# Weight split moved to the Pool engine, expert output matmuls re-placed on the tensor engine, y evacuated in two halves, and image loads brought forward in the prologue

A Trainium2 kernel in raw Bass, reviewed for correctness before it was run.

## The reference

~~~python
import numpy as np
import jax
import jax.numpy as jnp
def _softmax(x, axis=-1):
    return jax.nn.softmax(x, axis=axis)
def _gelu(x):
    return jax.nn.gelu(x, approximate=True)
def _silu(x):
    return jax.nn.silu(x)
def _sigmoid(x):
    return jax.nn.sigmoid(x)
def _layernorm(x, axis=-1, eps=1e-05):
    m = jnp.mean(x, axis=axis, keepdims=True)
    v = jnp.var(x, axis=axis, keepdims=True)
    return (x - m) / jnp.sqrt(v + eps)
def _scatter_add(tgt, idx, src, axis=0):
    return tgt.at[idx].add(src)
def _segment_sum(src, seg, n):
    return jax.ops.segment_sum(src, seg, n)
kernel_name = 'mk_vit_tower_cls_d1_tok_img512_r4_650008'
def setup_inputs(seed: int=0):
    np.random.seed(seed)
    _w = jnp.asarray
    def _rec_inputs():
        import jax
        import jax.numpy as jnp
        _rk = jax.random.key(seed)
        x = -0.000356955 + 1 * jax.random.normal(jax.random.fold_in(_rk, 1), (64, 3, 224, 224), jnp.float32)
        cls_tok = 0.02 * jax.random.normal(jax.random.fold_in(_rk, 5), (1, 1, 128), jnp.float32)
        return (x, cls_tok)
    x, cls_tok = _rec_inputs()
    def _L0_tok_setup():
        import jax, jax.numpy as jnp
        import numpy as np
        P = 16
        SHIFT = P // 2
        EPS = 1e-05
        def _shift2d(img, dy, dx):
            H, W = (img.shape[2], img.shape[3])
            pad = ((0, 0), (0, 0), (max(dy, 0), max(-dy, 0)), (max(dx, 0), max(-dx, 0)))
            z = jnp.pad(img, pad)
            return z[:, :, max(-dy, 0):max(-dy, 0) + H, max(-dx, 0):max(-dx, 0) + W]
        def _patchify(img):
            B, C, H, W = img.shape
            nH, nW = (H // P, W // P)
            t = img.reshape(B, C, nH, P, nW, P).transpose(0, 2, 4, 1, 3, 5)
            return t.reshape(B, nH * nW, C * P * P)
        key = jax.random.key(seed)
        ks = jax.random.split(key, 8)
        B, C, H, Wd = (128, 3, 224, 224)
        embed_dim = 128
        d_main = embed_dim // 2
        d_shift = embed_dim // 8
        fan_in = C * P * P
        std = 0.02
        x = jax.random.normal(ks[0], (B, C, H, Wd), dtype=jnp.float32)
        W_main = jax.random.normal(ks[1], (d_main, fan_in), dtype=jnp.float32) * std
        b_main = jnp.zeros((d_main,), dtype=jnp.float32)
        W_sx = jax.random.normal(ks[2], (d_shift, fan_in), dtype=jnp.float32) * std
        b_sx = jnp.zeros((d_shift,), dtype=jnp.float32)
        W_sy = jax.random.normal(ks[3], (d_shift, fan_in), dtype=jnp.float32) * std
        b_sy = jnp.zeros((d_shift,), dtype=jnp.float32)
        ln_g = jnp.ones((embed_dim,), dtype=jnp.float32)
        ln_b = jnp.zeros((embed_dim,), dtype=jnp.float32)
        return {'x': x, 'W_main': W_main, 'b_main': b_main, 'W_sx': W_sx, 'b_sx': b_sx, 'W_sy': W_sy, 'b_sy': b_sy, 'ln_g': ln_g, 'ln_b': ln_b}
    _L0_tok_all = _L0_tok_setup()
    _L0_tok_in = {k: v for k, v in _L0_tok_all.items() if k in ('W_main', 'b_main', 'W_sx', 'b_sx', 'W_sy', 'b_sy', 'ln_g', 'ln_b')}
    del _L0_tok_all
    def _L0_attn_setup():
        import jax, jax.numpy as jnp
        import numpy as np
        DIM = 128
        NUM_HEADS = 8
        HEAD_DIM = DIM // NUM_HEADS
        SCALE = HEAD_DIM ** (-0.5)
        key = jax.random.key(seed)
        k_x, k_qkv, k_proj, k_pb = jax.random.split(key, 4)
        x = jax.random.normal(k_x, (2, 1024, DIM), dtype=jnp.float32)
        w_qkv = jax.random.normal(k_qkv, (3 * DIM, DIM), dtype=jnp.float32) * DIM ** (-0.5)
        w_proj = jax.random.normal(k_proj, (DIM, DIM), dtype=jnp.float32) * DIM ** (-0.5)
        b_proj = jax.random.normal(k_pb, (DIM,), dtype=jnp.float32) * 0.01
        return {'x': x, 'w_qkv': w_qkv, 'w_proj': w_proj, 'b_proj': b_proj}
    _L0_attn_all = _L0_attn_setup()
    _L0_attn_in = {k: v for k, v in _L0_attn_all.items() if k in ('w_qkv', 'w_proj', 'b_proj')}
    del _L0_attn_all
    def _L0_ffn_setup():
        import jax, jax.numpy as jnp
        import numpy as np
        TOP_K = 6
        CAP_FACTOR = 2.0
        key = jax.random.key(seed)
        ks = jax.random.split(key, 9)
        B, S, D, F, E, SH = (4, 512, 128, 64, 64, 2)
        return {'x': jax.random.normal(ks[0], (B, S, D), jnp.float32), 'router_w': jax.random.normal(ks[1], (E, D), jnp.float32) * 0.02, 'bias': jnp.zeros((E,), jnp.float32), 'shared_w_gate': jax.random.normal(ks[2], (SH, F, D), jnp.float32) * 0.02, 'shared_w_up': jax.random.normal(ks[3], (SH, F, D), jnp.float32) * 0.02, 'shared_w_down': jax.random.normal(ks[4], (SH, D, F), jnp.float32) * 0.02, 'w_gate': jax.random.normal(ks[5], (E, F, D), jnp.float32) * 0.02, 'w_up': jax.random.normal(ks[6], (E, F, D), jnp.float32) * 0.02, 'w_down': jax.random.normal(ks[7], (E, D, F), jnp.float32) * 0.02}
    _L0_ffn_all = _L0_ffn_setup()
    _L0_ffn_in = {k: v for k, v in _L0_ffn_all.items() if k in ('router_w', 'bias', 'shared_w_gate', 'shared_w_up', 'shared_w_down', 'w_gate', 'w_up', 'w_down')}
    del _L0_ffn_all
    return {'x': x, 'cls_tok': cls_tok, 'L0_tok_W_main': _L0_tok_in['W_main'], 'L0_tok_b_main': _L0_tok_in['b_main'], 'L0_tok_W_sx': _L0_tok_in['W_sx'], 'L0_tok_b_sx': _L0_tok_in['b_sx'], 'L0_tok_W_sy': _L0_tok_in['W_sy'], 'L0_tok_b_sy': _L0_tok_in['b_sy'], 'L0_tok_ln_g': _L0_tok_in['ln_g'], 'L0_tok_ln_b': _L0_tok_in['ln_b'], 'L0_attn_w_qkv': _L0_attn_in['w_qkv'], 'L0_attn_w_proj': _L0_attn_in['w_proj'], 'L0_attn_b_proj': _L0_attn_in['b_proj'], 'L0_ffn_router_w': _L0_ffn_in['router_w'], 'L0_ffn_bias': _L0_ffn_in['bias'], 'L0_ffn_shared_w_gate': _L0_ffn_in['shared_w_gate'], 'L0_ffn_shared_w_up': _L0_ffn_in['shared_w_up'], 'L0_ffn_shared_w_down': _L0_ffn_in['shared_w_down'], 'L0_ffn_w_gate': _L0_ffn_in['w_gate'], 'L0_ffn_w_up': _L0_ffn_in['w_up'], 'L0_ffn_w_down': _L0_ffn_in['w_down']}
def reference(x, cls_tok, L0_tok_W_main, L0_tok_b_main, L0_tok_W_sx, L0_tok_b_sx, L0_tok_W_sy, L0_tok_b_sy, L0_tok_ln_g, L0_tok_ln_b, L0_attn_w_qkv, L0_attn_w_proj, L0_attn_b_proj, L0_ffn_router_w, L0_ffn_bias, L0_ffn_shared_w_gate, L0_ffn_shared_w_up, L0_ffn_shared_w_down, L0_ffn_w_gate, L0_ffn_w_up, L0_ffn_w_down):
    import jax
    import jax.numpy as jnp
    def _L0_tok_ref(x, W_main, b_main, W_sx, b_sx, W_sy, b_sy, ln_g, ln_b):
        import jax, jax.numpy as jnp
        import numpy as np
        P = 16
        SHIFT = P // 2
        EPS = 1e-05
        def _shift2d(img, dy, dx):
            H, W = (img.shape[2], img.shape[3])
            pad = ((0, 0), (0, 0), (max(dy, 0), max(-dy, 0)), (max(dx, 0), max(-dx, 0)))
            z = jnp.pad(img, pad)
            return z[:, :, max(-dy, 0):max(-dy, 0) + H, max(-dx, 0):max(-dx, 0) + W]
        def _patchify(img):
            B, C, H, W = img.shape
            nH, nW = (H // P, W // P)
            t = img.reshape(B, C, nH, P, nW, P).transpose(0, 2, 4, 1, 3, 5)
            return t.reshape(B, nH * nW, C * P * P)
        def proj(img, W, b):
            return jnp.einsum('bnf,of->bno', _patchify(img), W) + b
        main = proj(x, W_main, b_main)
        xl = proj(_shift2d(x, 0, -SHIFT), W_sx, b_sx)
        xr = proj(_shift2d(x, 0, SHIFT), W_sx, b_sx)
        yu = proj(_shift2d(x, -SHIFT, 0), W_sy, b_sy)
        yd = proj(_shift2d(x, SHIFT, 0), W_sy, b_sy)
        tok = jnp.concatenate([main, xl, xr, yu, yd], axis=-1)
        mu = jnp.mean(tok, axis=-1, keepdims=True)
        var = jnp.mean(jnp.square(tok - mu), axis=-1, keepdims=True)
        return (tok - mu) * jax.lax.rsqrt(var + EPS) * ln_g + ln_b
    def _L0_attn_ref(x, w_qkv, w_proj, b_proj):
        import jax, jax.numpy as jnp
        import numpy as np
        DIM = 128
        NUM_HEADS = 8
        HEAD_DIM = DIM // NUM_HEADS
        SCALE = HEAD_DIM ** (-0.5)
        B, N, D = x.shape
        H, Hd = (NUM_HEADS, HEAD_DIM)
        qkv = (x @ w_qkv.T).reshape(B, N, 3, H, Hd).transpose(2, 0, 3, 1, 4)
        q, k, v = (qkv[0], qkv[1], qkv[2])
        attn = jnp.einsum('bhqd,bhkd->bhqk', q, k) * SCALE
        attn = jax.nn.softmax(attn, axis=-1)
        out = jnp.einsum('bhqk,bhkd->bhqd', attn, v)
        out = out.transpose(0, 2, 1, 3).reshape(B, N, D)
        return out @ w_proj.T + b_proj
    def _L0_ffn_ref(x, router_w, bias, shared_w_gate, shared_w_up, shared_w_down, w_gate, w_up, w_down):
        import jax, jax.numpy as jnp
        import numpy as np
        TOP_K = 6
        CAP_FACTOR = 2.0
        B, S, D = x.shape
        E = router_w.shape[0]
        K = TOP_K
        N = B * S
        C = max(1, int(N * K * CAP_FACTOR / E))
        router_logits = jnp.einsum('bsd,ed->bse', x, router_w) + bias
        hg = jnp.einsum('bsd,efd->bsef', x, shared_w_gate)
        hu = jnp.einsum('bsd,efd->bsef', x, shared_w_up)
        shared_out = jnp.einsum('bsef,edf->bsd', jax.nn.silu(hg) * hu, shared_w_down)
        shared_out = shared_out / shared_w_gate.shape[0]
        router_probs = jax.nn.softmax(router_logits, axis=-1)
        topk_p, topk_i = jax.lax.top_k(router_probs, K)
        topk_p = topk_p / (jnp.sum(topk_p, axis=-1, keepdims=True) + 1e-09)
        x_flat = x.reshape(N, D)
        flat_e = topk_i.reshape(-1)
        flat_g = topk_p.reshape(-1)
        token_ids = jnp.repeat(jnp.arange(N), K)
        order = jnp.argsort(flat_e)
        se = flat_e[order]
        st = token_ids[order]
        sg = flat_g[order]
        M = se.shape[0]
        pos = jnp.arange(M)
        is_first = jnp.concatenate([jnp.ones((1,), bool), se[1:] != se[:-1]])
        group_starts = jax.lax.cummax(pos * is_first.astype(pos.dtype))
        slot = pos - group_starts
        valid = slot < C
        safe_slot = jnp.where(valid, slot, C)
        expert_in = jnp.zeros((E, C + 1, D), x.dtype).at[se, safe_slot].set(x_flat[st])
        expert_gate = jnp.zeros((E, C + 1), x.dtype).at[se, safe_slot].set(sg)
        expert_tok = jnp.full((E, C + 1), N, jnp.int32).at[se, safe_slot].set(st.astype(jnp.int32))
        expert_mask = jnp.zeros((E, C + 1), bool).at[se, safe_slot].set(valid)
        expert_in = expert_in[:, :C]
        expert_gate = expert_gate[:, :C]
        expert_tok = expert_tok[:, :C]
        expert_mask = expert_mask[:, :C]
        hg = jnp.einsum('ecd,efd->ecf', expert_in, w_gate)
        hu = jnp.einsum('ecd,efd->ecf', expert_in, w_up)
        expert_out = jnp.einsum('ecf,edf->ecd', jax.nn.silu(hg) * hu, w_down)
        fm = expert_mask.reshape(-1)
        dst = jnp.where(fm, expert_tok.reshape(-1), N)
        fg = jnp.where(fm, expert_gate.reshape(-1), jnp.zeros((), x.dtype))
        sparse = jax.ops.segment_sum(fg[:, None] * expert_out.reshape(-1, D), dst, num_segments=N + 1)[:N]
        return shared_out + sparse.reshape(B, S, D)
    h = _L0_tok_ref(x, L0_tok_W_main, L0_tok_b_main, L0_tok_W_sx, L0_tok_b_sx, L0_tok_W_sy, L0_tok_b_sy, L0_tok_ln_g, L0_tok_ln_b)
    h = jnp.concatenate([jnp.broadcast_to(cls_tok, (h.shape[0], 1, h.shape[2])), h], axis=1)
    h = h + _L0_attn_ref(_layernorm(h, axis=-1), L0_attn_w_qkv, L0_attn_w_proj, L0_attn_b_proj)
    h = h + _L0_ffn_ref(_layernorm(h, axis=-1), L0_ffn_router_w, L0_ffn_bias, L0_ffn_shared_w_gate, L0_ffn_shared_w_up, L0_ffn_shared_w_down, L0_ffn_w_gate, L0_ffn_w_up, L0_ffn_w_down)
    return h
_drawn_inputs = setup_inputs
def setup_inputs(seed=0):
    import zlib
    import numpy as np
    out = dict(_drawn_inputs(seed))
    spreads = {'L0_tok_b_main': (0.0, 0.1),
     'L0_tok_b_sx': (0.0, 0.1),
     'L0_tok_b_sy': (0.0, 0.1),
     'L0_tok_ln_g': (1.0, 0.2),
     'L0_tok_ln_b': (0.0, 0.1),
     'L0_ffn_bias': (0.0, 0.8)}
    factors = {'cls_tok': 3.266,
     'L0_attn_b_proj': 5.948,
     'L0_ffn_router_w': 8.0,
     'L0_ffn_shared_w_gate': 8.0,
     'L0_ffn_shared_w_up': 8.0,
     'L0_ffn_shared_w_down': 8.0,
     'L0_ffn_w_gate': 8.0,
     'L0_ffn_w_up': 8.0,
     'L0_ffn_w_down': 8.0}
    for name, (base, spread) in spreads.items():
        noise = np.random.default_rng([zlib.crc32(name.encode()), seed]).standard_normal(out[name].shape)
        drawn = base * np.exp(spread * noise) if base else spread * noise
        out[name] = jnp.asarray(drawn.astype(out[name].dtype))
    for name, factor in factors.items():
        out[name] = (out[name] * factor).astype(out[name].dtype)
    return out
~~~

## The kernel before

This version passed the check below.

Parts that the change does not touch are left out, as marked.

~~~python
from contextlib import ExitStack
import concourse.bass as bass
from concourse import mybir
F32 = mybir.dt.float32
F32R = mybir.dt.float32r
BF16 = mybir.dt.bfloat16
ALU = mybir.AluOpType
ACT = mybir.ActivationFunctionType
AX_X = mybir.AxisListType.X
D = 128
HEADS, HD = 8, 16
PS, HP = 16, 8
GRID = 14
NTOK = 1 + GRID * GRID
PAIR = 2 * NTOK
COLS = PAIR + 2
T = 99
START = [0, T, NTOK, NTOK + T]
WIDTH = [T, NTOK - T, T, NTOK - T]
EXPERTS, TOPK, F = 64, 6, 64
ROUTED = EXPERTS // 2
UNITS = ROUTED + 1
EPS = 1e-5
GATE_EPS = 1e-9
LOWEST = -104.0
FILLER = -1e30
CHOSEN = 1.0
CREDITS_Y = 2
ROUTE_STEPS = 12
CONV_AT = {0: 2, 1: 2, 2: 2, 3: 2}
BY_POOL = list(range(6, ROUTED))
HALVES = 16
STORE_AT, LOAD_AT = 8, 14
SLOTS = 8
def vit_layer(nc, x, conv_w, conv_b, masks, perm, ident, cls_tok, ln_g, ln_b, w_qk, w_v, w_p, b_proj,
              w_r, b_r, w_gate, w_up, w_down, before, out):
    B = x.shape[0]
    PAIRS = B // 2
    CAPACITY = float(max(1, int(B * NTOK * TOPK * 2.0 / EXPERTS)))
    with ExitStack() as ctx:
        def sb(name, shape, dt=F32):
            return ctx.enter_context(nc.sbuf_tensor(name, shape, dt))
        def sem(name):
            return ctx.enter_context(nc.semaphore(name))
        def sems(name, n):
            return [sem(f"{name}{i}") for i in range(n)]
        gate_ps = ctx.enter_context(nc.psum_tensor("gate_ps", [128, 2, 512], F32))
        up_ps = ctx.enter_context(nc.psum_tensor("up_ps", [128, 512], F32))
        y_ps = ctx.enter_context(nc.psum_tensor("y_ps", [128, 512], F32))
        A = ctx.enter_context(nc.psum_tensor("A", [128, 4, 512], F32))
        SCORES = A[0:T, 0:2, 0:PAIR].rearrange("p a (h k) -> p a h k", h=2)
# ... lines 52 to 66 left out
        half_neg = sb("half_neg", [T, 4])
        gate_hi = sb("gate_hi", [128, UNITS, 128], F32R)
        gate_lo = sb("gate_lo", [128, UNITS, 128], F32R)
        up_hi = sb("up_hi", [128, UNITS, 128], F32R)
        up_lo = sb("up_lo", [128, UNITS, 128], F32R)
        down_sb = sb("down_sb", [128, UNITS, 128])
        stage = down_sb[:].rearrange("p u m -> p (u m)")
        image = sb("image", [96, 2 * GRID, GRID * PS])
        raw = sb("raw", [128, COLS])
# ... lines 76 to 84 left out
        q_sb = sb("q_sb", [128, 2, COLS])
        k_sb = sb("k_sb", [128, 2, 4, PAIR])
        v_sb = sb("v_sb", [T, 4, HEADS, 32])
        negmax = sb("negmax", [T, 8, 4])
# ... lines 89 to 91 left out
        rwide = [xn, out_sb]
        prob = sb("prob", [T, 2, 4, NTOK + 1])
        probT = sb("probT", [T, 2, 2, 4, T])
        heads = sb("heads", [128, 2, COLS])
# ... lines 96 to 113 left out
        counts = sb("counts", [T, EXPERTS])
        share_sb = sb("share_sb", [EXPERTS, PAIR])
        spread = sb("spread", [128, SLOTS, PAIR])
        x_hi = sb("x_hi", [128, PAIR], F32R)
        x_lo = sb("x_lo", [128, PAIR], F32R)
        tanh = sb("tanh", [128, 2, PAIR])
        hidden = sb("hidden", [128, 3, PAIR])
        y_sb = heads[:, 0, :]
        consts_in = sem("consts_in")
        weights_in = sem("weights_in")
        stage_in = sem("stage_in")
        split_step = sem("split_step")
        presets = sem("presets")
        image_in = sem("image_in")
        conv_done = sem("conv_done")
        conv_read = sem("conv_read")
        raw_step = sem("raw_step")
# ... lines 131 to 170 left out
        rank_done = sem("rank_done")
        share_tok_ready = sem("share_tok_ready")
        share_t = sem("share_t")
        share_sb_ready = sem("share_sb_ready")
        spread_in = sems("spread_in", SLOTS)
        x_hi_ready = sem("x_hi_ready")
        x_lo_ready = sem("x_lo_ready")
        resid_copied = sem("resid_copied")
        gate_done = sem("gate_done")
        up_done = sem("up_done")
        tanh_done = sem("tanh_done")
        silu_done = sem("silu_done")
        gated_done = sem("gated_done")
        hidden_done = sem("hidden_done")
        y_done = sem("y_done")
        y_read = sem("y_read")
        y_t = sem("y_t")
        out_added = sem("out_added")
        out_stored = sem("out_stored")
        out_free = sem("out_free")
        NCONST = 17
        x_view = x.rearrange("(p b) c (t y) x -> p c y b t x", b=2, y=PS)
        out_view = out.rearrange("(p b) t d -> p t b d", b=2)
        IMAGE = 12 * 16
        FILLED = 2 * 16 * ROUTED // SLOTS
        STORED = 2 * 16
        def combo(c):
            return c // 4, c // 2 % 2, c % 2
        def hold(eng, sem_, value):
            eng.wait_ge(sem_, value)
            eng.nop(nofuse=True)
        block = ctx.enter_context(nc.Block())
        @block.sync
        def _(sp):
            for dst, src in ((conv_sb[:], conv_w.rearrange("p (a b) -> p a b", a=HP)),
# ... lines 206 to 208 left out
                             (wp_sb[:], w_p.rearrange("p (a b) -> p a b", a=2)), (wr_sb[:], w_r),
                             (before_f, before.rearrange("p (a b) -> p a b", a=2))):
                sp.dma_start(dst, src).then_inc(consts_in, 16)
            def load_part(p, n):
                g, c, b = n // 6, n // 2 % 3, n % 2
                w = GRID * PS - HP * g
                sp.dma_start(image[48 * g + 16 * c:48 * g + 16 * c + 16, GRID * b:GRID * (b + 1), 0:w],
                             x_view[p, c, :, b, :, HP * g:HP * g + w]).then_inc(image_in, 16)
            def load_image(p):
                for n in range(12):
                    load_part(p, n)
            load_image(0)
            for dst, src in ((lng_sb, ln_g), (lnb_sb, ln_b), (bproj_sb, b_proj), (brout_sb, b_r)):
                sp.dma_start(dst[:], src).then_inc(consts_in, 16)
            sp.dma_start(stage, w_gate).then_inc(stage_in, 16)
            sp.wait_ge(split_step, 2)
            sp.dma_start(stage, w_up).then_inc(stage_in, 16)
            sp.wait_ge(split_step, 4)
            sp.dma_start(stage, w_down).then_inc(weights_in, 16)
            for p in (1, 2):
                sp.wait_ge(conv_done, p)
                load_image(p)
            def store(p):
                sp.wait_ge(out_added, p + 1 + CREDITS_Y)
                for half in range(2):
                    w = WIDTH[half]
                    sp.dma_start(out_view[p, T * half:T * half + w],
                                 out_sb[0:w].rearrange("t (b h) d -> t h b d", h=2)[:, half]
                                 ).then_inc(out_stored, 16)
                sp.wait_ge(out_stored, STORED * (p + 1))
                sp.sem_inc(out_free, 1)
            def fill(k):
                for e in range(2):
                    sp.dma_start(spread[F * e:F * e + F, k % SLOTS, :],
                                 share_sb[2 * k + e:2 * k + e + 1, :].unsqueeze(1).to_broadcast([1, F, PAIR])
                                 ).then_inc(spread_in[k % SLOTS], 16)
            def serve(p, base, first, more):
                sp.wait_ge(share_sb_ready, p + 1)
                for k in range(ROUTED):
                    if k >= SLOTS:
                        sp.wait_ge(hidden_done, base + (k - SLOTS + 2))
                    elif not first:
                        sp.wait_ge(hidden_done, base + (k + ROUTED - SLOTS - UNITS + 2))
                    fill(k)
                    if k == STORE_AT and not first:
                        store(p - 1)
                    if k == LOAD_AT and more:
                        sp.wait_ge(conv_done, p + 3)
                    if LOAD_AT <= k < LOAD_AT + 12 and more:
                        load_part(p + 3, k - LOAD_AT)
            serve(0, 0, True, True)
            with sp.Fori(0, PAIRS - 4) as n:
                serve(sp.snap(n + 1), sp.snap((n + 1) * UNITS), False, True)
            for p in range(PAIRS - 3, PAIRS):
                serve(p, p * UNITS, False, False)
            store(PAIRS - 1)
        @block.tensor
        def _(pe):
            mm, tr = nc.tensor.matmul, nc.tensor.transpose
            ident_t = id_sb[0:T, 0:T]
            def conv(lo, hi):
                for px in range(lo, hi):
                    last = mm(A[:, 0, 0:2 * GRID * GRID].rearrange("p (t x) -> p t x", x=GRID),
                              conv_sb[:, px, :],
# ... lines 273 to 280 left out
            def scores(c, h):
                b, g, half = combo(c)
                j = 2 * b + half
                for r in (2 * h, 2 * h + 1):
                    last = mm(SCORES[:, h, r % 2], q_sb[:, g, START[j]:START[j] + T],
                              k_sb[:, g, r, NTOK * b:NTOK * (b + 1)], start=True, stop=True)
                last.then_inc(score_halves, 1)
            def transpose_probs(c, kt, lo, hi):
                for r in range(lo, hi):
                    last = tr(A[0:T, 2, T * r:T * (r + 1)], prob[:, c % 2, r, T * kt:T * kt + T], ident_t)
                if hi == 4:
                    last.then_inc(pt_done[kt][c], 1)
            def weigh_values(c):
# ... lines 294 to 301 left out
            def conv_part(u, pixels):
                if u in CONV_AT:
                    lo = sum(n for at, n in CONV_AT.items() if at < u)
                    if lo == 0:
                        pe.wait_ge(image_in, pixels)
                    last = conv(lo, lo + CONV_AT[u])
                    if lo + CONV_AT[u] == HP:
                        last.then_inc(conv_done, 1)
            def values(c, v):
                if c == 0:
                    pe.wait_ge(v_ready, v)
                pe.wait_ge(pt_ready[1][c], v)
                if c:
                    pe.wait_ge(pv_read[c - 1], v)
                weigh_values(c)
            def attention(u, v, halves, v_conv):
                if u == 0:
                    pe.wait_ge(raw_ready, v)
                    for j in range(4):
                        last = tr(A[0:T, 1, 128 * j:128 * j + 128], raw[:, START[j]:START[j] + T], perm_sb[:])
                    last.then_inc(raw_t, 1)
                if u == 5:
                    pe.wait_ge(xn1_ready, v)
                    pe.wait_ge(out_added, v)
                    tokens_to_features(A[:, 2, :], xn).then_inc(xn1_t, 1)
                if u in (6, 7):
                    if u == 6:
                        pe.wait_ge(xT1_ready, v)
                        if v_conv is not None:
                            pe.wait_ge(conv_read, v_conv)
                    for n in (2 * (u - 6), 2 * (u - 6) + 1):
                        mm(A[:, (3 + n) % 4, 0:PAIR], wqk_sb[:, n, :], xT1[:, 0:PAIR],
                           start=True, stop=True).then_inc(qk_done[n], 1)
                if u == 8:
# ... lines 336 to 341 left out
                        pe.wait_ge(qk_ready[n], v)
                if 8 <= u < 17:
                    c = u - 8
                    for h in range(2):
                        if c:
                            pe.wait_ge(exp_halves, halves + (2 * c - 1 + h))
                        if c < 8:
                            scores(c, h)
                        if c > 1 and h == 0:
                            pe.wait_ge(pt_ready[1][c - 2], v)
                        if c:
                            transpose_probs(c - 1, 0, 2 * h, 2 * h + 2)
                    if c > 1:
                        values(c - 2, v)
                    if c:
                        pe.wait_ge(pt_ready[0][c - 1], v)
                        transpose_probs(c - 1, 1, 0, 4)
                if u == 17:
                    values(7, v)
                if u == 18:
                    pe.wait_ge(rwide_ready, v)
                    for g in range(2):
                        last = tokens_to_features(A[:, g, :], rwide[g])
                    last.then_inc(rwide_t, 1)
                if u == 19:
                    pe.wait_ge(heads_ready, v)
                    for j in range(4):
                        for g in range(2):
                            last = mm(A[0:T, 2, 128 * j:128 * j + 128], heads[:, g, START[j]:START[j] + T],
                                      wp_sb[:, g, :], start=(g == 0), stop=(g == 1))
                    last.then_inc(proj_done, 1)
# ... lines 373 to 377 left out
                    for j in range(4):
                        last = mm(A[0:T, 3, EXPERTS * j:EXPERTS * (j + 1)], xT2[:, START[j]:START[j] + T], wr_sb[:],
                                  start=True, stop=True)
                    last.then_inc(logits_done, 1)
                if u == 29:
                    pe.wait_ge(chosen_ready, v)
                    for j in range(5):
                        for i in range(min(j, 3) + 1):
                            kind = 0 if i == j else 1
                            last = mm(A[0:T, 2, EXPERTS * j:EXPERTS * (j + 1)], before_sb[0:WIDTH[i], kind, :],
                                      chosen[0:WIDTH[i], i, :], start=(i == 0), stop=(i == min(j, 3)))
                    last.then_inc(rank_done, 1)
                if u == 31:
                    pe.wait_ge(share_tok_ready, v)
                    tokens_to_features(A[:, 3, :], share_tok).then_inc(share_t, 1)
            def expert_in(i, n0, n1, v):
                if i == 0:
                    pe.wait_ge(x_lo_ready, v)
                if i != 1:
                    pe.wait_ge(silu_done, n1 if i == 0 else n0)
                for w, xs, s, e in ((gate_hi, x_lo, True, False), (gate_lo, x_hi, False, False),
                                    (gate_hi, x_hi, False, True)):
                    last = mm(gate_ps[:, i % 2, 0:PAIR], w[:, i, :], xs[:], start=s, stop=e)
                last.then_inc(gate_done, 1)
                pe.wait_ge(gated_done, n1)
                for w, xs, s, e in ((up_hi, x_lo, True, False), (up_lo, x_hi, False, False),
                                    (up_hi, x_hi, False, True)):
                    last = mm(up_ps[:, 0:PAIR], w[:, i, :], xs[:], start=s, stop=e)
                last.then_inc(up_done, 1)
            def expert_out(i, base):
                pe.wait_ge(hidden_done, base + (i + 2))
                last = mm(y_ps[:, 0:PAIR], down_sb[:, i, :], hidden[:, i % 3, :],
                          start=(i == 0), stop=(i == UNITS - 1))
                if i == UNITS - 1:
                    last.then_inc(y_done, 1)
            def experts_and_attention(v, base, v_next, halves, v_conv, pixels):
                for i in range(UNITS):
                    expert_in(i, base + i, base + (i + 1), v)
                    if i >= 2:
                        expert_out(i - 2, base)
                    if v_next is not None:
                        attention(i, v_next, halves, v_conv)
                    if pixels is not None:
                        conv_part(i, pixels)
                expert_out(UNITS - 2, base)
                expert_out(UNITS - 1, base)
                pe.wait_ge(y_read, v)
                for j in range(4):
                    last = tr(A[0:T, 2, 128 * j:128 * j + 128], y_sb[:, START[j]:START[j] + T], id_sb[:])
                last.then_inc(y_t, 1)
            pe.wait_ge(consts_in, 16 * 15)
            pe.wait_ge(presets, 5)
            pe.wait_ge(image_in, IMAGE)
            conv(0, HP).then_inc(conv_done, 1)
            for u in range(UNITS):
                attention(u, 1, 0, 2)
                conv_part(u, 2 * IMAGE)
            pe.wait_ge(weights_in, 16)
            pe.wait_ge(split_step, 4)
            with pe.Fori(0, PAIRS - 2) as p:
                experts_and_attention(pe.snap(p + 1), pe.snap(p * UNITS), pe.snap(p + 2), pe.snap(HALVES * (p + 1)),
                                      pe.snap(p + 3), IMAGE * (p + 3))
            experts_and_attention(PAIRS - 1, (PAIRS - 2) * UNITS, PAIRS, HALVES * (PAIRS - 1), None, None)
            experts_and_attention(PAIRS, (PAIRS - 1) * UNITS, None, None, None, None)
        @block.scalar
        def _(act):
            go = nc.scalar.activation
            def patches(part, v):
                bank = A[:, 0, 0:2 * GRID * GRID]
                if part == 0:
                    act.wait_ge(conv_done, v)
                if part < 2:
                    pad = (pad_y, pad_x)[part]
                    for to, of in ((64, 96), (96, 64)):
                        go(pad[to:to + 32, :, 1:1 + GRID, 1:1 + GRID],
                           bank[of:of + 32].rearrange("p (b t x) -> p b t x", b=2, x=GRID), ACT.Copy,
                           scale=mask_sb[of:of + 32, part:part + 1])
                else:
                    go(raw[:, 0:PAIR].rearrange("p (b n) -> p b n", b=2)[:, :, 1:NTOK],
                       bank.rearrange("p (b n) -> p b n", b=2), ACT.Identity, bias=conv_bias[:, 0:1]
                       ).then_inc(conv_read, 1)
            def exponentials(c, h, halves):
                b, g, half = combo(c)
                act.wait_ge(max_halves, halves + (2 * c + h + 1))
                for r in (2 * h, 2 * h + 1):
                    last = go(prob[:, c % 2, r, 0:NTOK], SCORES[:, h, r % 2], ACT.Exp,
                              bias=negmax[:, c, r:r + 1],
                              accum_out=sums[:, 2 * b + half, 4 * g + r:4 * g + r + 1])
                last.then_inc(exp_halves, 1)
            def attention(u, v, halves, v_conv):
                if u == 5:
                    act.wait_ge(xn1_t, v)
                    go(xT1[:, 0:PAIR], A[:, 2, 0:PAIR], ACT.Copy).then_inc(xT1_ready, 1)
                if u in (6, 7):
                    n = 2 * (u - 6) + 1
                    act.wait_ge(qk_done[n], v)
                    for r in range(4):
                        last = go(k_sb[32 * r:32 * r + 32, n // 2, r, :],
                                  A[32 * r:32 * r + 32, (3 + n) % 4, 0:PAIR], ACT.Copy)
                    last.then_inc(qk_ready[n], 1)
                if u == 8:
                    act.wait_ge(v_done, v)
                    go(v_sb[:, :, :, 0:HD], A[0:T, 3, :].rearrange("p (j h d) -> p j h d", j=4, h=HEADS), ACT.Copy
                       ).then_inc(v_ready, 1)
                if 9 <= u < 17:
                    c = u - 9
                    exponentials(c, 1, halves)
                    act.wait_ge(pt_done[0][c], v)
                    go(probT[:, c % 2, 0], A[0:T, 2, 0:4 * T].rearrange("p (r q) -> p r q", r=4), ACT.Copy
                       ).then_inc(pt_ready[0][c], 1)
                if 8 <= u < 16:
                    exponentials(u - 8, 0, halves)
                if u == 23:
                    act.wait_ge(xn2_t, v)
                    go(xT2[:, 0:PAIR], A[:, 1, 0:PAIR], ACT.Copy).then_inc(xT2_ready, 1)
                if u == 26:
                    act.wait_ge(shifted_ready, v)
                    go(expl[:], shifted[:, :, 0:EXPERTS], ACT.Exp).then_inc(expl_ready, 1)
                if u == 4 and v_conv is not None:
                    for part in range(3):
                        patches(part, v_conv)
            def expert(i, n2):
                act.wait_ge(gate_done, n2)
                go(tanh[:, i % 2, :], gate_ps[:, i % 2, 0:PAIR], ACT.Tanh, scale=0.5).then_inc(tanh_done, 1)
            def take_shares(v, fillings):
                act.wait_ge(share_t, v)
                if fillings is not None:
                    for k in (ROUTED - 2, ROUTED - 1):
                        act.wait_ge(spread_in[k % SLOTS], fillings)
                go(share_sb[:], A[0:EXPERTS, 3, 0:PAIR], ACT.Copy, scale=0.5).then_inc(share_sb_ready, 1)
            def hand_over(v, units):
                act.wait_ge(up_done, units)
                act.wait_ge(xT2_ready, v)
                go(x_hi[:], xT2[:, 0:PAIR], ACT.Copy).then_inc(x_hi_ready, 1)
            def read_y(v):
                act.wait_ge(y_done, v)
                go(y_sb[:, 0:PAIR], y_ps[:, 0:PAIR], ACT.Copy).then_inc(y_read, 1)
            act.wait_ge(consts_in, 16 * 15)
            act.wait_ge(presets, 5)
            act.sem_inc(tanh_done, 1)
            for part in range(3):
                patches(part, 1)
            for u in range(UNITS):
                attention(u, 1, 0, 2)
            take_shares(1, None)
            hand_over(1, 1)
            def experts_and_attention(base, v, v_next, halves, fillings, v_conv):
                for i in range(UNITS):
                    expert(i, base + (i + 2))
                    attention(i, v_next, halves, v_conv)
                take_shares(v_next, fillings)
                hand_over(v_next, base + (UNITS + 1))
                read_y(v)
            with act.Fori(0, PAIRS - 2) as p:
                experts_and_attention(act.snap(p * UNITS), act.snap(p + 1), act.snap(p + 2),
                                      act.snap(HALVES * (p + 1)), act.snap((p + 1) * FILLED), act.snap(p + 3))
            experts_and_attention((PAIRS - 2) * UNITS, PAIRS - 1, PAIRS, HALVES * (PAIRS - 1),
                                  (PAIRS - 1) * FILLED, None)
            for i in range(UNITS):
                expert(i, (PAIRS - 1) * UNITS + i + 2)
            read_y(PAIRS)
        @block.vector
        def _(dve):
            V = nc.vector
# ... lines 542 to 549 left out
            def normalise(k, dst, src, v):
                dve.wait_ge(rstd_ready[k], v)
                for j in range(4):
                    last = V.tensor_scalar(dst[:, j, :], src[:, j, :], mv[:, k, j, 0:1], rstd[:, k, j:j + 1],
                                           ALU.subtract, ALU.mult)
                return last
            def attention(u, v, halves, route):
                tok = A[0:T, 1, :].rearrange("p (j d) -> p j d", j=4)
                if u == 0:
# ... lines 559 to 567 left out
                if u in (6, 7):
                    n = 2 * (u - 6)
                    dve.wait_ge(qk_done[n], v)
                    V.tensor_scalar(q_sb[:, n // 2, 0:PAIR], A[:, (3 + n) % 4, 0:PAIR], HD ** -0.5, None, ALU.mult
                                    ).then_inc(qk_ready[n], 1)
                if 8 <= u < 16:
                    c = u - 8
                    for h in range(2):
                        dve.wait_ge(score_halves, halves + (2 * c + h + 1))
                        V.tensor_reduce(negmax[:, c, 2 * h:2 * h + 2], SCORES[:, h], AX_X, ALU.max, negate=True
                                        ).then_inc(max_halves, 1)
# ... lines 579 to 590 left out
                if u == 16:
                    dve.wait_ge(exp_halves, halves + HALVES)
                    V.reciprocal(rinv[:], sums[:]).then_inc(rinv_done, 1)
                if u == 17:
# ... lines 595 to 601 left out
                if u == 18:
                    dve.wait_ge(rwide_t, v)
                    dve.wait_ge(pv_read[7], v)
                    for g in range(2):
                        last = V.tensor_tensor(heads[:, g, 0:PAIR], heads[:, g, 0:PAIR], A[:, g, 0:PAIR], ALU.mult)
                    last.then_inc(heads_ready, 1)
                if u == 19:
# ... lines 609 to 625 left out
                if u == 25:
                    dve.wait_ge(route_step, route + 2)
                    V.tensor_tensor(logit[:], logit[:], lmax[:].unsqueeze(2).to_broadcast([T, 4, EXPERTS]),
                                    ALU.subtract).then_inc(route_step, 1)
                    dve.wait_ge(route_step, route + 3)
                    V.tensor_scalar(shifted[:, :, 0:EXPERTS], logit[:], LOWEST, None, ALU.max
                                    ).then_inc(shifted_ready, 1)
                if u == 26:
# ... lines 634 to 644 left out
                if u == 28:
                    dve.wait_ge(route_step, route + 6)
                    V.tensor_scalar(chosen[:], marked[:, :, 0:EXPERTS], CHOSEN, None, ALU.is_equal
                                    ).then_inc(chosen_ready, 1)
                    dve.wait_ge(expl_ready, v)
# ... lines 650 to 674 left out
            def expert(i, n2, fillings):
                h = hidden[:, i % 3, :]
                dve.wait_ge(tanh_done, n2)
                V.scalar_tensor_tensor(h, tanh[:, i % 2, :], 1.0, gate_ps[:, i % 2, 0:PAIR], ALU.add, ALU.mult
                                       ).then_inc(silu_done, 1)
                dve.wait_ge(silu_done, n2)
                dve.wait_ge(up_done, n2)
                V.tensor_tensor(h, h, up_ps[:, 0:PAIR], ALU.mult).then_inc(gated_done, 1)
                if i in BY_POOL:
                    return
                dve.wait_ge(gated_done, n2)
                if i < ROUTED:
                    dve.wait_ge(spread_in[i % SLOTS], fillings + 32 * (i // SLOTS + 1))
                    V.tensor_tensor(h, h, spread[:, i % SLOTS, :], ALU.mult).then_inc(hidden_done, 1)
                else:
                    dve.wait_ge(hidden_done, n2 - 1)
                    V.tensor_scalar(h, h, 0.25, None, ALU.mult).then_inc(hidden_done, 1)
            def add_output(v):
                dve.wait_ge(y_t, v)
# ... lines 694 to 699 left out
                V.memset(t, 0.0)
            V.memset(topr[:], FILLER)
            V.memset(shifted[:], FILLER)
            V.memset(half_neg[:], -0.5).then_inc(presets, 4)
            dve.sem_inc(silu_done, 1)
            dve.sem_inc(gated_done, 1)
            dve.sem_inc(hidden_done, 1)
            dve.sem_inc(gate_done, 1)
            dve.sem_inc(up_done, 1)
            dve.sem_inc(out_added, CREDITS_Y)
            dve.sem_inc(out_free, CREDITS_Y)
            dve.sem_inc(resid_copied, 1)
            dve.wait_ge(consts_in, 16 * 15)
            V.tensor_copy(before_sb[:], before_f).then_inc(presets, 1)
            dve.wait_ge(presets, 5)
            for n, (hi, lo) in enumerate(((gate_hi, gate_lo), (up_hi, up_lo))):
                flat = hi[:].rearrange("p u m -> p (u m)")
                dve.wait_ge(stage_in, 16 * (n + 1))
                V.tensor_copy(flat, stage).then_inc(split_step, 1)
                dve.wait_ge(split_step, 2 * n + 1)
                V.tensor_tensor(lo[:].rearrange("p u m -> p (u m)"), stage, flat.bitcast(F32), ALU.subtract
                                ).then_inc(split_step, 1)
            for u in range(UNITS):
                attention(u, 1, 0, 0)
            def experts_and_attention(base, fillings, v, v_next, halves, route):
                for i in range(UNITS):
                    expert(i, base + (i + 2), fillings)
                    attention(i, v_next, halves, route)
                add_output(v)
            with dve.Fori(0, PAIRS - 2) as p:
                experts_and_attention(dve.snap(p * UNITS), dve.snap(p * FILLED), dve.snap(p + 1), dve.snap(p + 2),
                                      dve.snap(HALVES * (p + 1)), dve.snap(ROUTE_STEPS * (p + 1)))
            experts_and_attention((PAIRS - 2) * UNITS, (PAIRS - 2) * FILLED, PAIRS - 1, PAIRS,
                                  HALVES * (PAIRS - 1), ROUTE_STEPS * (PAIRS - 1))
            for i in range(UNITS):
                expert(i, (PAIRS - 1) * UNITS + i + 2, (PAIRS - 1) * FILLED)
            add_output(PAIRS)
        @block.gpsimd
        def _(pool):
            G = nc.gpsimd
            def root(k, v):
                hold(pool, var_ready[k], v)
                G.tensor_scalar(var_eps[:, k, :], mv[:, k, :, 1], EPS, None, ALU.add).then_inc(eps_added[k], 1)
                pool.wait_ge(eps_added[k], v)
                G.tensor_tensor(rstd[:, k, :], var_eps[:, k, :], half_neg[:], ALU.pow).then_inc(rstd_ready[k], 1)
            def neighbours(v):
                pool.wait_ge(conv_read, v)
                for pad, sem_, places in ((pad_y, raw_step, ((64, 2, 1), (96, 0, 1))),
                                          (pad_x, raw_ready, ((64, 1, 2), (96, 1, 0)))):
                    for at, dy, dx in places:
                        dst = raw[at:at + 32, 0:PAIR].rearrange("p (b n) -> p b n", b=2)[:, :, 1:NTOK].rearrange(
                            "p b (t x) -> p b t x", x=GRID)
                        last = G.tensor_tensor(dst, dst, pad[at:at + 32, :, dy:dy + GRID, dx:dx + GRID], ALU.add)
                    last.then_inc(sem_, 1)
                    pool.wait_ge(sem_, v)
            def attention(u, v, v_conv):
                if u == 0:
                    root(0, v)
                if u == 1:
                    pool.wait_ge(z_ready, v)
                    G.tensor_tensor(xn[:], xn[:], lng_sb[:].unsqueeze(1).to_broadcast([T, 4, 128]), ALU.mult
                                    ).then_inc(scaled, 1)
                    pool.wait_ge(scaled, v)
                    G.tensor_tensor(h0[:], xn[:], lnb_sb[:].unsqueeze(1).to_broadcast([T, 4, 128]), ALU.add).then_inc(shifted_h0, 1)
                    hold(pool, shifted_h0, v)
                    G.tensor_copy(h0[0:1, 2, :], cls_sb[:])
                    G.tensor_copy(h0[0:1, 0, :], cls_sb[:]).then_inc(h0_ready, 1)
                if u == 3:
                    root(1, v)
                if u == 4:
                    pool.wait_ge(xn1_ready, v)
                    G.tensor_tensor(h0[:], h0[:], bproj_sb[:].unsqueeze(1).to_broadcast([T, 4, 128]), ALU.add).then_inc(h0_biased, 1)
                if u == 20:
                    root(2, v)
                if u == 5 and v_conv is not None:
                    pool.wait_ge(h0_biased, v)
                    neighbours(v_conv)
            def expert(i, n2, fillings):
                if i in BY_POOL:
                    pool.wait_ge(gated_done, n2)
                    pool.wait_ge(spread_in[i % SLOTS], fillings + 32 * (i // SLOTS + 1))
                    G.tensor_tensor(hidden[:, i % 3, :], hidden[:, i % 3, :], spread[:, i % SLOTS, :], ALU.mult
                                    ).then_inc(hidden_done, 1)
            def hand_over(v):
                pool.wait_ge(x_hi_ready, v)
                G.tensor_tensor(x_lo[:], xT2[:, 0:PAIR], x_hi[:].bitcast(F32), ALU.subtract).then_inc(x_lo_ready, 1)
                pool.wait_ge(h1_ready, v)
                hold(pool, out_added, v + 1)
                G.tensor_copy(resid[:], h1[:]).then_inc(resid_copied, 1)
            pool.wait_ge(consts_in, 16 * 15)
            pool.wait_ge(presets, 5)
            neighbours(1)
            for u in range(UNITS):
                attention(u, 1, 2)
            hand_over(1)
            def experts_and_attention(base, fillings, v_next, v_conv):
                for i in range(UNITS):
                    expert(i, base + (i + 2), fillings)
                    attention(i, v_next, v_conv)
                hand_over(v_next)
            with pool.Fori(0, PAIRS - 2) as p:
                experts_and_attention(pool.snap(p * UNITS), pool.snap(p * FILLED),
                                      pool.snap(p + 2), pool.snap(p + 3))
            experts_and_attention((PAIRS - 2) * UNITS, (PAIRS - 2) * FILLED, PAIRS, None)
            for i in range(UNITS):
                expert(i, (PAIRS - 1) * UNITS + i + 2, (PAIRS - 1) * FILLED)
def kernel(**inputs):
    import numpy as np
    import concourse.bacc as bacc
    from concourse.bass_utils import run_bass_kernel_spmd as run
    a = {k: np.asarray(v) for k, v in inputs.items()}
    f4 = np.float32
    P = PS
# ... lines 813 to 855 left out
    args = [nc.dram_tensor(f"in_{k}", v.shape, mybir.dt.from_np(v.dtype), kind="ExternalInput").ap()
            for k, v in arrays.items()]
    shape = (a["x"].shape[0], NTOK, D)
    args.append(nc.dram_tensor("out_0", shape, F32, kind="ExternalOutput").ap())
    vit_layer(nc, **dict(zip(list(arrays) + ["out"], args)))
# ... lines 861 to 863 left out
~~~

## The change

The change shortens the prologue and removes stalls from the steady loop. The hi/lo split of the gate and up weights moves from Vector to Pool after unit 6, so Vector starts the first pair's attention at once, and images 1 and 2 load between the weight stages. On the tensor engine each `expert_out(i - 2)` fills the gap between the gate and up products, or sits late inside attention for units 9 to 16. ScalarE copies the expert sum out in two pieces so that the first two transposes start early.

~~~diff
--- before.py
+++ after.py
@@ -29,8 +29,9 @@
 ROUTE_STEPS = 12
 CONV_AT = {0: 2, 1: 2, 2: 2, 3: 2}
 BY_POOL = list(range(6, ROUTED))
 HALVES = 16
+PRODUCT_LATE = range(9, 17)
 STORE_AT, LOAD_AT = 8, 14
 SLOTS = 8
 def vit_layer(nc, x, conv_w, conv_b, masks, perm, ident, cls_tok, ln_g, ln_b, w_qk, w_v, w_p, b_proj,
               w_r, b_r, w_gate, w_up, w_down, before, out):
@@ -182,8 +183,9 @@
         silu_done = sem("silu_done")
         gated_done = sem("gated_done")
         hidden_done = sem("hidden_done")
         y_done = sem("y_done")
+        y_half_read = sem("y_half_read")
         y_read = sem("y_read")
         y_t = sem("y_t")
         out_added = sem("out_added")
         out_stored = sem("out_stored")
@@ -220,15 +222,16 @@
             load_image(0)
             for dst, src in ((lng_sb, ln_g), (lnb_sb, ln_b), (bproj_sb, b_proj), (brout_sb, b_r)):
                 sp.dma_start(dst[:], src).then_inc(consts_in, 16)
             sp.dma_start(stage, w_gate).then_inc(stage_in, 16)
+            sp.wait_ge(conv_done, 1)
+            load_image(1)
             sp.wait_ge(split_step, 2)
             sp.dma_start(stage, w_up).then_inc(stage_in, 16)
+            sp.wait_ge(conv_done, 2)
+            load_image(2)
             sp.wait_ge(split_step, 4)
             sp.dma_start(stage, w_down).then_inc(weights_in, 16)
-            for p in (1, 2):
-                sp.wait_ge(conv_done, p)
-                load_image(p)
             def store(p):
                 sp.wait_ge(out_added, p + 1 + CREDITS_Y)
                 for half in range(2):
                     w = WIDTH[half]
@@ -313,9 +316,9 @@
                 pe.wait_ge(pt_ready[1][c], v)
                 if c:
                     pe.wait_ge(pv_read[c - 1], v)
                 weigh_values(c)
-            def attention(u, v, halves, v_conv):
+            def attention(u, v, halves, v_conv, last_product):
                 if u == 0:
                     pe.wait_ge(raw_ready, v)
                     for j in range(4):
                         last = tr(A[0:T, 1, 128 * j:128 * j + 128], raw[:, START[j]:START[j] + T], perm_sb[:])
@@ -353,8 +356,9 @@
                             transpose_probs(c - 1, 0, 2 * h, 2 * h + 2)
                     if c > 1:
                         values(c - 2, v)
                     if c:
+                        last_product()
                         pe.wait_ge(pt_ready[0][c - 1], v)
                         transpose_probs(c - 1, 1, 0, 4)
                 if u == 17:
                     values(7, v)
@@ -389,17 +393,18 @@
                     last.then_inc(rank_done, 1)
                 if u == 31:
                     pe.wait_ge(share_tok_ready, v)
                     tokens_to_features(A[:, 3, :], share_tok).then_inc(share_t, 1)
-            def expert_in(i, n0, n1, v):
+            def expert_in(i, n0, n1, v, between):
                 if i == 0:
                     pe.wait_ge(x_lo_ready, v)
                 if i != 1:
                     pe.wait_ge(silu_done, n1 if i == 0 else n0)
                 for w, xs, s, e in ((gate_hi, x_lo, True, False), (gate_lo, x_hi, False, False),
                                     (gate_hi, x_hi, False, True)):
                     last = mm(gate_ps[:, i % 2, 0:PAIR], w[:, i, :], xs[:], start=s, stop=e)
                 last.then_inc(gate_done, 1)
+                between()
                 pe.wait_ge(gated_done, n1)
                 for w, xs, s, e in ((up_hi, x_lo, True, False), (up_lo, x_hi, False, False),
                                     (up_hi, x_hi, False, True)):
                     last = mm(up_ps[:, 0:PAIR], w[:, i, :], xs[:], start=s, stop=e)
@@ -411,27 +416,31 @@
                 if i == UNITS - 1:
                     last.then_inc(y_done, 1)
             def experts_and_attention(v, base, v_next, halves, v_conv, pixels):
                 for i in range(UNITS):
-                    expert_in(i, base + i, base + (i + 1), v)
-                    if i >= 2:
-                        expert_out(i - 2, base)
+                    def last_product():
+                        if i >= 2:
+                            expert_out(i - 2, base)
+                    late = v_next is not None and i in PRODUCT_LATE
+                    expert_in(i, base + i, base + (i + 1), v, (lambda: None) if late else last_product)
                     if v_next is not None:
-                        attention(i, v_next, halves, v_conv)
+                        attention(i, v_next, halves, v_conv, last_product)
                     if pixels is not None:
                         conv_part(i, pixels)
                 expert_out(UNITS - 2, base)
                 expert_out(UNITS - 1, base)
-                pe.wait_ge(y_read, v)
+                pe.wait_ge(y_half_read, v)
                 for j in range(4):
+                    if j == 2:
+                        pe.wait_ge(y_read, v)
                     last = tr(A[0:T, 2, 128 * j:128 * j + 128], y_sb[:, START[j]:START[j] + T], id_sb[:])
                 last.then_inc(y_t, 1)
             pe.wait_ge(consts_in, 16 * 15)
             pe.wait_ge(presets, 5)
             pe.wait_ge(image_in, IMAGE)
             conv(0, HP).then_inc(conv_done, 1)
             for u in range(UNITS):
-                attention(u, 1, 0, 2)
+                attention(u, 1, 0, 2, lambda: None)
                 conv_part(u, 2 * IMAGE)
             pe.wait_ge(weights_in, 16)
             pe.wait_ge(split_step, 4)
             with pe.Fori(0, PAIRS - 2) as p:
@@ -510,9 +519,10 @@
                 act.wait_ge(xT2_ready, v)
                 go(x_hi[:], xT2[:, 0:PAIR], ACT.Copy).then_inc(x_hi_ready, 1)
             def read_y(v):
                 act.wait_ge(y_done, v)
-                go(y_sb[:, 0:PAIR], y_ps[:, 0:PAIR], ACT.Copy).then_inc(y_read, 1)
+                go(y_sb[:, 0:NTOK + 1], y_ps[:, 0:NTOK + 1], ACT.Copy).then_inc(y_half_read, 1)
+                go(y_sb[:, NTOK + 1:PAIR], y_ps[:, NTOK + 1:PAIR], ACT.Copy).then_inc(y_read, 1)
             act.wait_ge(consts_in, 16 * 15)
             act.wait_ge(presets, 5)
             act.sem_inc(tanh_done, 1)
             for part in range(3):
@@ -711,15 +721,8 @@
             dve.sem_inc(resid_copied, 1)
             dve.wait_ge(consts_in, 16 * 15)
             V.tensor_copy(before_sb[:], before_f).then_inc(presets, 1)
             dve.wait_ge(presets, 5)
-            for n, (hi, lo) in enumerate(((gate_hi, gate_lo), (up_hi, up_lo))):
-                flat = hi[:].rearrange("p u m -> p (u m)")
-                dve.wait_ge(stage_in, 16 * (n + 1))
-                V.tensor_copy(flat, stage).then_inc(split_step, 1)
-                dve.wait_ge(split_step, 2 * n + 1)
-                V.tensor_tensor(lo[:].rearrange("p u m -> p (u m)"), stage, flat.bitcast(F32), ALU.subtract
-                                ).then_inc(split_step, 1)
             for u in range(UNITS):
                 attention(u, 1, 0, 0)
             def experts_and_attention(base, fillings, v, v_next, halves, route):
                 for i in range(UNITS):
@@ -790,8 +793,16 @@
             pool.wait_ge(presets, 5)
             neighbours(1)
             for u in range(UNITS):
                 attention(u, 1, 2)
+                if u == 6:
+                    for n, (hi, lo) in enumerate(((gate_hi, gate_lo), (up_hi, up_lo))):
+                        flat = hi[:].rearrange("p u m -> p (u m)")
+                        pool.wait_ge(stage_in, 16 * (n + 1))
+                        G.tensor_copy(flat, stage).then_inc(split_step, 1)
+                        pool.wait_ge(split_step, 2 * n + 1)
+                        G.tensor_tensor(lo[:].rearrange("p u m -> p (u m)"), stage, flat.bitcast(F32), ALU.subtract
+                                        ).then_inc(split_step, 1)
             hand_over(1)
             def experts_and_attention(base, fillings, v_next, v_conv):
                 for i in range(UNITS):
                     expert(i, base + (i + 2), fillings)
~~~

## The check

The check is the build for the chip, then a run in the instruction-level simulator with its race detector on. The run must end, and the outputs must be finite and agree with the reference within bounds. The ways it can end:

A. it passes
B. a data race: two accesses to the same memory (SBUF, PSUM or DRAM) that nothing orders, a PSUM bank conflict among them
C. a semaphore race: a wait that different increments can meet, or an increment or clear that is not ordered with a wait and can change what the wait sees
D. deadlock or hang: instructions wait on each other for ever, whether the build finds the cycle, the simulator stops, or the run times out
E. NaN or inf turns up in an output or on the way
F. wrong values: finite, but they differ from the reference by more than the check allows
G. a read of memory that was never written or still holds another tile's data, or an access out of bounds
H. the build refuses the kernel: no space, an operand or instruction that the hardware rules do not allow, or a check of the builder such as low-precision accumulation
I. the chip stops the program with an error

## The review, before the run

**`hidden`, three slots.** This is the main hazard of moving `expert_out`. Vector's `expert(i)` overwrites slot `i % 3`, last read by `expert_out(i - 3)`. Vector waits `tanh_done`, and ScalarE's tanh waits `gate_done` at `base + (i + 2)`. With the credit of 1, that value means gate product i has completed. `expert_out(i - 3)` is now issued in unit i-1, either between gate and up or inside `attention(i - 1)`. Both places precede gate i in the in-order matmul stream. At the pair boundary 33 % 3 = 0, and products 30, 31 and 32 are issued before the next pair's gate 0. Safe.

**Each product issued exactly once.** `PRODUCT_LATE` is 9..16. The call in attention sits under `8 <= u < 17` and `if c`, which is u = 9..16. Unit 8 has c = 0 and is not late. The last pair has `v_next` None, so nothing is late there. The prologue passes an empty lambda. `last_product` reads `i` within its own iteration. The `y_ps` order stays 0..32, with `start` on 0 and `stop` on 32.

**Deadlock from the earlier wait.** Up product i now follows the wait for hidden(i-2).
- For Vector-made units, up i already waited `gated_done` of i-1, which Vector issues after hidden(i-2).
- Pool makes units 6..31. Hidden(6), needed in unit 8, follows `neighbours`, which needs `conv_done` from unit 3.
- Hidden(21), needed in unit 23, follows `root(2, v)` at Pool's unit 20. That needs variance statistics which Vector must produce before the second normalisation, so from earlier units.
- Spread fills depend on `hidden_done` eight units back.

No cycle appears. The late placement only relaxes the wait.

**y halves.** ScalarE writes columns 0:198 and then 198:394. Transposes j = 0 and 1 read 0:99 and 99:198, which the first copy covers exactly. Transposes j = 2 and 3 read 197:296 and 296:395 after `y_read`. Column 394 lies outside both the old and the new copy, so its state is unchanged. The transposes write bank 2 of `A` while ScalarE reads `y_ps`, a different bank. The tensor engine still waits `y_read` before the next `start` on `y_ps`. `y_half_read` rises once per pair against a wait of `v`.

**Prologue chain.** `conv_done` 1 releases `load_image(1)`, giving `image_in` = 384. That releases the second convolution in units 0..3 and so `conv_done` 2. ScalarE's patches at unit 4 then give `conv_read` 2, and Pool's `neighbours(2)` runs at unit 5. Pool reaches the split at unit 6 with `stage_in` 16 satisfied by a load issued early. `split_step` 2 releases `w_up`, giving `stage_in` 32 and then steps 3 and 4. SP waits `conv_done` 2, loads image 2, waits `split_step` 4 and loads `w_down`. Pool never waits on anything behind `split_step` 4.

**`stage`/`down_sb` and `image` reuse.** Each overwrite of `stage` waits for the subtract that last read it (`split_step` 2, then 4). Each image load waits for the convolution that read the previous one. The tensor engine waits `weights_in` and `split_step` 4 before the first expert.

**Pool legality and numerics.** Both operands are in SBUF, so the Trainium skill's "GPSIMD Engine Reference" rule against PSUM is respected. Pool already subtracts an F32 view of an F32R tensor into F32R for `x_lo`. The copy is followed by `pool.wait_ge(split_step, 2 * n + 1)` before the dependent subtract. Pool being slower affects only time.

**Least trusted place.** It is `G.tensor_copy(flat, stage)` on Pool. A Pool copy from F32 to F32R is not shown elsewhere, and other Pool copies and `tensor_scalar` calls that follow a wait go through `hold`, while this one uses a plain `wait_ge`. Those other waits take loop-dependent counts, whereas here the value is the constant 16 or 32. The ordering is the same with or without the extra nop.

Chances: A 87%, B 3%, C 2%, D 2%, E 0.5%, F 2%, G 0.5%, H 2.5%, I 0.5%.

Forecast: A

## The result

The version passed the check.

## An earlier try

An earlier version of this change deadlocked:

~~~text
DeadlockException: Deadlock detected!
simulate(): machine quiescent with 65 timeline(s) still parked — deadlock:
  core 0 I-2789: parked on SemWait { wait: SyncWait { sync_type: semaphore, id: 106, ant_name: Some("conv_done"), wait_mode: sem_ge_imm, wait_value: Some(2), wait_reg: None }, receive_overhead_ns: 8 }
  core 0 I-2790: parked on DeviceAcquire { device: Engine { engine: Activation, component: WAIT_STAGE }, role: OTHER, parts: DeviceParts { mask: 65535, mode: 0 } }
  core 0 I-2791: parked on DeviceAcquire { device: Engine { engine: Activation, component: WAIT_STAGE }, role: OTHER, parts: DeviceParts { mask: 65535, mode: 0 } }
  core 0 I-2792: parked on DeviceAcquire { device: Engine { engine: Activation, component: WAIT_STAGE }, role: OTHER, parts: DeviceParts { mask: 65535, mode: 0 } }
  core 0 I-2793: parked on DeviceAcquire { device: Engine { engine: Activation, component: WAIT_STAGE }, role: OTHER, parts: DeviceParts { mask: 65535, mode: 0 } }
  core 0 I-2795: parked on DeviceAcquire { device: Engine { engine: Activation, component: WAIT_STAGE }, role: OTHER, parts: DeviceParts { mask: 65535, mode: 0 } }
[cut]
~~~

From that version to this one:

~~~diff
--- before.py
+++ after.py
@@ -217,25 +217,26 @@
                 sp.dma_start(image[48 * g + 16 * c:48 * g + 16 * c + 16, GRID * b:GRID * (b + 1), 0:w],
                              x_view[p, c, :, b, :, HP * g:HP * g + w]).then_inc(image_in, 16)
             def load_image(p):
                 for n in range(12):
                     load_part(p, n)
             load_image(0)
             for dst, src in ((lng_sb, ln_g), (lnb_sb, ln_b), (bproj_sb, b_proj), (brout_sb, b_r)):
                 sp.dma_start(dst[:], src).then_inc(consts_in, 16)
             sp.dma_start(stage, w_gate).then_inc(stage_in, 16)
+            sp.wait_ge(conv_done, 1)
+            load_image(1)
             sp.wait_ge(split_step, 2)
             sp.dma_start(stage, w_up).then_inc(stage_in, 16)
+            sp.wait_ge(conv_done, 2)
+            load_image(2)
             sp.wait_ge(split_step, 4)
             sp.dma_start(stage, w_down).then_inc(weights_in, 16)
-            for p in (1, 2):
-                sp.wait_ge(conv_done, p)
-                load_image(p)
             def store(p):
                 sp.wait_ge(out_added, p + 1 + CREDITS_Y)
                 for half in range(2):
                     w = WIDTH[half]
                     sp.dma_start(out_view[p, T * half:T * half + w],
                                  out_sb[0:w].rearrange("t (b h) d -> t h b d", h=2)[:, half]
                                  ).then_inc(out_stored, 16)
                 sp.wait_ge(out_stored, STORED * (p + 1))
                 sp.sem_inc(out_free, 1)
~~~

## Which parts matter

Each of these was run through the same check:

- the change without its part at lines 514 to 794 (from `go(y_sb[:, 0:PAIR], y_ps[:, 0:PAIR], ACT.Copy).then_inc(y_read, 1)`) of the kernel before: deadlocked ("DeadlockException: Deadlock detected! / simulate(): machine quiescent with 14 timeline(s) still parked — deadlock: /   core 0 I-1818: parked on DeviceAcquire { device: Engine { engine: PE, component: WAIT_STAGE }, role: OTHER, parts: DeviceParts { mask: 65535, mode: 0 } }")

## Why

**Prologue order on SP.** This is the riskiest part, and the earlier try decides it.

In that try SP ran `sp.wait_ge(split_step, 2)`, the `w_up` load, `sp.wait_ge(split_step, 4)` and the `w_down` load. Only then did it reach `for p in (1, 2):` with `load_image(p)`.

On Pool the split stands after unit 6. Unit 5 comes before it and calls `neighbours(v_conv)`, which waits `conv_read` 2. ScalarE raises that in `patches` at its unit 4, after `act.wait_ge(conv_done, v)` with v = 2. The tensor engine raises `conv_done` 2 at the end of unit 3's convolution part, and unit 0 of that convolution first waits `image_in` at 2 * 192 = 384.

SP held the load that would supply 384 behind `split_step` 2. Pool held `split_step` 2 behind the convolution. The printed message agrees: its first parked line is a wait on `conv_done` with value 2, and the printed lines after it are parked on Activation's wait stage.

The present version issues `load_image(1)` after `sp.wait_ge(conv_done, 1)` and before `sp.wait_ge(split_step, 2)`. `conv_done` 1 comes from `conv(0, HP)`, which of the images needs only image 0, so the circle is open.

By reading, leaving `load_image(1)` just behind the `split_step` 2 wait would close it again (not run). Image 2 is not needed by anything that leads to the split, so, as long as it stays behind its own `conv_done` 2 wait, its place looks like a matter of time only. The step from the earlier try to this version moved both loads together, so no run separates them.

**`y_half_read` and its wait.** The tensor engine waits `pe.wait_ge(y_half_read, v)`, and the only increment is on the first copy in `read_y`, once per pair.

The run without lines 514 to 794 kept that wait and restored the single copy, which raises only `y_read`. It deadlocked with the tensor engine's wait stage in the printed line. That line names no semaphore, so the link to `y_half_read` comes from reading. The restored split on Vector makes no cycle by reading, since `w_up` then needs only `conv_done` 1 and Vector's own `split_step` 2.

**Where y is cut.** The cut is at `NTOK + 1` = 198. Transposes j = 0 and 1 read 0:99 and 99:198, all within the first copy. A cut at `NTOK` = 197 would leave transpose 1 reading column 197 while the second copy writes it, with nothing ordering the two (not run). Transposes 2 and 3 follow `pe.wait_ge(y_read, v)`. That wait and the one on `y_half_read` together keep the next pair's `start` on `y_ps` behind both copies.

**Each product once.** `PRODUCT_LATE = range(9, 17)` matches where attention calls `last_product()`: inside `8 <= u < 17` and under `if c:`, so u = 9 to 16. A range starting at 8 would lose product 6, because c is 0 there. Dropping `v_next is not None` would lose eight products in the last pair. Either would leave products out of the sums (not run).

**`hidden` slots.** Vector writes slot i % 3 after `tanh_done` at base + i + 2. With the credit of 1, that means gate product i is complete. For i from 3, `expert_out(i - 3)`, the slot's last reader, is issued in unit i - 1, early or late, and so before gate i on the same engine. For i below 3 the last reader is product 30, 31 or 32 of the pair before, also issued before gate i.

**Earlier wait before the up product.** `expert_out(i - 2)` waits `hidden_done` at base + i, that is hidden 0 to i - 2. Vector or Pool makes hidden(i - 2) without needing up product i. The passing run confirms that no cycle arises.

**`stage`, which shares `down_sb`.** `w_up` waits `split_step` 2 and `w_down` waits 4, each raised by the subtract that last reads the old weights. `pool.wait_ge(split_step, 2 * n + 1)` orders each copy before its subtract. The experts start after `weights_in` and `split_step` 4.

**Not settled.** No run isolates the late placement, the Pool split alone or the y cut.

## On a chip

The Trainium skill's page "SBUF — State Buffer" says GpSimd and Vector share a port pair by exclusive lock, so the wide Pool subtracts may block Vector's prologue work, or be blocked by it, for a time that a correctness pass does not report. Whether Pool's F32 to F32R copy gives the same bits on the chip as in the simulator rests on nothing shown.

## The review in hindsight

The forecast was right. The deciding step was the prologue chain: "`conv_done` 1 releases `load_image(1)`, giving `image_in` = 384", followed through `conv_done` 2, `conv_read` 2 and `neighbours(2)` to the split. That is the chain which the earlier try broke by holding image 1 behind `split_step`. The line "`y_half_read` rises once per pair against a wait of `v`" names the pairing that the left-out run bears on.

Its least trusted place, `G.tensor_copy(flat, stage)`, held in the check. Doubt there was fair, since the printed code shows no other Pool copy from F32 to F32R, but the place where an earlier try failed was the chain. On that chain it stated the good order without adding that `load_image(1)` must stand ahead of `sp.wait_ge(split_step, 2)`.

Its explanation of `hold` by "loop-dependent counts" is a guess, since nothing shown says what `hold` is for. The plain wait `pool.wait_ge(scaled, v)` also has a loop-dependent count, but it stands before a `tensor_tensor`, not a copy or a `tensor_scalar`, so it does not decide the matter.

## What to carry to other kernels

When work moves to another engine, list everything that now stands before it in that engine's program. Then check that no queue holds a needed load behind a semaphore the moved work raises. Here that meant Pool's `neighbours(2)` ahead of the split, and SP's image load ahead of or behind the split's wait. When a new semaphore is added, confirm that its increment and its wait arrive together.
